# A change to a kernel

A Trainium2 kernel in Tile for eight cores. Each change is traced through the code before it is run; then its result is given, and at the end why.

## The inputs

From the reference program:

~~~python
kernel_name = 'mk_cond_resid_d2_seqx_r2_c85c95'
~~~

The reference program's inputs, by name, type and shape, before any split over the cores:

~~~text
x: bfloat16 [8, 512, 512]
cond_1024: bfloat16 [8, 512]
L0_cond_base_layer: bfloat16 [512, 512]
L0_cond_w1: bfloat16 [512, 512]
L0_cond_b1: bfloat16 [512]
L0_cond_w2: bfloat16 [512, 8192]
L0_cond_b2: bfloat16 [8192]
L0_cond_ln_g: bfloat16 [512]
L0_cond_ln_b: bfloat16 [512]
L1_cond_router_W: bfloat16 [1024, 8]
L1_cond_router_bias: bfloat16 [8]
L1_cond_w1: bfloat16 [512, 1024]
L1_cond_w3: bfloat16 [512, 1024]
L1_cond_w2: bfloat16 [1024, 512]
L1_cond_W1e: bfloat16 [8, 512, 512]
L1_cond_W2e: bfloat16 [8, 512, 512]
~~~

## The kernel

This version passes the check below.

~~~python
import concourse.bass as bass
from concourse import mybir
from concourse.masks import make_identity
from concourse.kernels.custom_comms.mesh import (
    tile_mesh_allgather_device,
    tile_mesh_einops_device,
)
BF = mybir.dt.bfloat16
F32 = mybir.dt.float32
ACT = mybir.ActivationFunctionType
ALU = mybir.AluOpType
AX = mybir.AxisListType
ALL = ("core_a", "core_b", "hbm")
GROUPS = [list(range(8))]
P = 128
C = 512
NE = 8
def input_shard_spec():
    return {
        "x": (ALL, None, None),
        "L0_cond_w2": (None, ALL),
        "L0_cond_b2": (ALL,),
    }
def kernel(tc, ins, outs):
    nc = tc.nc
    out = outs[0]
    from contextlib import ExitStack
    with ExitStack() as st:
        wp = st.enter_context(tc.tile_pool(name="w", bufs=1))
        kp = st.enter_context(tc.tile_pool(name="k", bufs=1))
        sp = st.enter_context(tc.tile_pool(name="s", bufs=2))
        psum = bass.MemoryType.PSUM
        psx = st.enter_context(tc.tile_pool(name="psx", bufs=4, space=psum))
        psa = st.enter_context(tc.tile_pool(name="psa", bufs=2, space=psum))
        pid = nc.vector.partition_id()
        cond = kp.tile([8, C], BF, name="cond")
        nc.sync.dma_start(cond[:], ins["cond_1024"][:, :])
        lng = kp.tile([P, 4], BF, name="lng")
        lnb = kp.tile([P, 4], BF, name="lnb")
        b1 = kp.tile([P, 4], BF, name="b1")
        nc.scalar.dma_start(lng[:], ins["L0_cond_ln_g"][:].rearrange("(p k) -> p k", k=4))
        nc.scalar.dma_start(lnb[:], ins["L0_cond_ln_b"][:].rearrange("(p k) -> p k", k=4))
        nc.scalar.dma_start(b1[:], ins["L0_cond_b1"][:].rearrange("(p k) -> p k", k=4))
        w1c = wp.tile([P, 4, C], BF, name="w1c")
        nc.sync.dma_start(w1c[:], ins["L0_cond_w1"][:, :].rearrange("(p k) i -> p k i", k=4))
        w2c = wp.tile([P, 4, 1024], BF, name="w2c")
        nc.sync.dma_start(w2c[:], ins["L0_cond_w2"][:, :].rearrange("(p k) i -> p k i", k=4))
        b2c = kp.tile([8, 1024], BF, name="b2c")
        nc.scalar.dma_start(b2c[:], ins["L0_cond_b2"][:].partition_broadcast(8))
        x_tok = kp.tile([P, 4, C], BF, name="x_tok")
        nc.sync.dma_start(x_tok[:], ins["x"][0].rearrange("(a p) c -> p a c", p=P))
        base = wp.tile([P, 4, C], BF, name="base")
        nc.sync.dma_start(base[:], ins["L0_cond_base_layer"][:, :].rearrange("(a p) c -> p a c", p=P))
        rW = wp.tile([P, 8, NE], BF, name="rW")
        nc.scalar.dma_start(rW[:], ins["L1_cond_router_W"][:, :].rearrange("(a p) e -> p a e", p=P))
        rb = kp.tile([P, NE], BF, name="rb")
        nc.scalar.dma_start(rb[:], ins["L1_cond_router_bias"][:].partition_broadcast(P))
        w1 = wp.tile([P, 4, 1024], BF, name="w1")
        w3 = wp.tile([P, 4, 1024], BF, name="w3")
        w2 = wp.tile([P, 8, C], BF, name="w2")
        nc.sync.dma_start(w1[:], ins["L1_cond_w1"][:, :].rearrange("(a p) e -> p a e", p=P))
        nc.sync.dma_start(w3[:], ins["L1_cond_w3"][:, :].rearrange("(a p) e -> p a e", p=P))
        nc.sync.dma_start(w2[:], ins["L1_cond_w2"][:, :].rearrange("(a p) e -> p a e", p=P))
        W1e, W2e = [], []
        for e in range(NE):
            t1 = wp.tile([P, 4, C], BF, name=f"W1e{e}")
            nc.sync.dma_start(t1[:], ins["L1_cond_W1e"][e].rearrange("(a p) h -> p a h", p=P))
            t2 = wp.tile([P, 4, C], BF, name=f"W2e{e}")
            nc.sync.dma_start(t2[:], ins["L1_cond_W2e"][e].rearrange("(a p) h -> p a h", p=P))
            W1e.append(t1)
            W2e.append(t2)
        ident = kp.tile([P, P], BF, name="ident")
        make_identity(nc, ident[:])
        ident2 = kp.tile([P, P], BF, name="ident2")
        nc.vector.tensor_scalar(ident2[:], ident[:], 2.0, None, op0=ALU.mult)
        st6 = kp.tile([8, 6], F32, name="st6")
        nc.vector.bn_stats(st6[:], cond[:])
        mv = kp.tile([8, 2], F32, name="mv")
        nc.vector.bn_aggr(mv[:], st6[:])
        rstd = kp.tile([8, 1], F32, name="rstd")
        vareps = kp.tile([8, 1], F32, name="vareps")
        mhalf = kp.tile([8, 1], F32, name="mhalf")
        nc.gpsimd.memset(mhalf[:], -0.5)
        nc.vector.tensor_scalar(vareps[:], mv[:, 1:2], 1e-5, None, op0=ALU.add)
        nc.gpsimd.tensor_tensor(rstd[:], vareps[:], mhalf[:], op=ALU.pow)
        ln = kp.tile([8, C], BF, name="ln")
        nc.vector.tensor_scalar(ln[:], cond[:], mv[:, 0:1], rstd[:], op0=ALU.subtract, op1=ALU.mult)
        pt = psa.tile([P, 4, 8], BF, name="pt", tag="psA")
        for k in range(4):
            nc.tensor.transpose(pt[:, k, :], ln[:, k::4], ident[0:8, 0:8])
        aeT = kp.tile([P, 4, 8], BF, name="aeT")
        lngf = kp.tile([P, 4], F32, name="lngf")
        lnbf = kp.tile([P, 4], F32, name="lnbf")
        b1f = kp.tile([P, 4], F32, name="b1f")
        nc.vector.tensor_copy(lngf[:], lng[:])
        nc.vector.tensor_copy(lnbf[:], lnb[:])
        nc.vector.tensor_copy(b1f[:], b1[:])
        for k in range(4):
            nc.vector.tensor_scalar(aeT[:, k, :], pt[:, k, :], lngf[:, k : k + 1], lnbf[:, k : k + 1],
                                    op0=ALU.mult, op1=ALU.add)
        ph = psa.tile([P, 4, 8], F32, name="ph", tag="psB")
        for i in range(4):
            for k in range(4):
                nc.tensor.matmul(ph[:, i, :], lhsT=w1c[:, k, i::4], rhs=aeT[:, k, :], start=k == 0, stop=k == 3)
        hT = kp.tile([P, 4, 8], BF, name="hT")
        for i in range(4):
            nc.scalar.activation(hT[:, i, :], ph[:, i, :], ACT.Gelu, bias=b1f[:, i : i + 1])
        mine = kp.tile([8, 1024], BF, name="mine")
        for n in range(2):
            px = psa.tile([8, C], F32, name="px", tag="psA")
            for i in range(4):
                nc.tensor.matmul(px[:], lhsT=hT[:, i, :], rhs=w2c[:, i, n * C : (n + 1) * C], start=i == 0, stop=i == 3)
            nc.vector.tensor_add(mine[:, n * C : (n + 1) * C], px[:], b2c[:, n * C : (n + 1) * C])
        xw = kp.tile([8, 1024], BF, name="xw")
        tile_mesh_einops_device(tc, xw[:], mine[:], rearrange="R S c -> S R c", replica_groups=GROUPS)
        ptc = psa.tile([P, 4, 8], BF, name="ptc", tag="psB")
        for k in range(4):
            nc.tensor.transpose(ptc[:, k, :], cond[:, k * P : (k + 1) * P], ident[0:8, 0:8])
        condT = kp.tile([P, 4, 8], BF, name="condT")
        nc.vector.tensor_copy(condT[:], ptc[:])
        condB = kp.tile([P, 4, P], BF, name="condB")
        nc.vector.tensor_copy(condB[:], condT[:, :, bass.ds(pid, 1)].to_broadcast([P, 4, P]))
        xT = kp.tile([P, 4, C], BF, name="xT")
        for k in range(4):
            ptx = psa.tile([P, C], BF, name="ptx", tag="psA")
            for a in range(4):
                nc.tensor.transpose(ptx[:, a * P : (a + 1) * P], x_tok[:, a, k * P : (k + 1) * P], ident[:])
            if k % 2:
                nc.scalar.copy(xT[:, k, :], ptx[:])
            else:
                nc.vector.tensor_copy(xT[:, k, :], ptx[:])
        px1 = []
        for j in range(4):
            t = psx.tile([P, C], F32, name="px1", tag="psx")
            for k in range(4):
                nc.tensor.matmul(t[:], lhsT=base[:, k, j * P : (j + 1) * P], rhs=xT[:, k, :], start=k == 0, stop=False)
            nc.tensor.matmul(t[:], lhsT=ident2[:], rhs=xT[:, j, :], start=False, stop=False)
            px1.append(t)
        pab = psa.tile([P, 8, 8], BF, name="pab", tag="psA")
        for r in range(8):
            nc.tensor.transpose(pab[:, r, :], xw[:, r::8], ident[0:8, 0:8])
        ab = kp.tile([P, 8, 8], BF, name="ab")
        nc.vector.tensor_copy(ab[:], pab[:].rearrange("p r s -> p s r"))
        pu = psa.tile([8, C], F32, name="pu", tag="psB")
        for s in range(4):
            nc.tensor.matmul(pu[:], lhsT=ab[:, s, :], rhs=xT[:, s, :], start=s == 0, stop=s == 3)
        pbT = psa.tile([8, 4, P], BF, name="pbT", tag="psA")
        for s in range(4):
            nc.tensor.transpose(pbT[:, s, :], ab[:, 4 + s, :], ident[:])
        bT = kp.tile([8, 4, P], BF, name="bT")
        nc.vector.tensor_copy(bT[:], pbT[:])
        uT = kp.tile([8, C], BF, name="uT")
        nc.vector.tensor_copy(uT[:], pu[:])
        x1T = kp.tile([P, 4, C], BF, name="x1T")
        for j in range(4):
            nc.tensor.matmul(px1[j][:], lhsT=bT[:, j, :], rhs=uT[:], start=False, stop=True)
            if j % 2:
                nc.scalar.copy(x1T[:, j, :], px1[j][:])
            else:
                nc.vector.tensor_copy(x1T[:, j, :], px1[j][:])
        x1 = kp.tile([P, 4, C], BF, name="x1")
        for a in range(4):
            ptx = psa.tile([P, C], BF, name="ptx1", tag="psA")
            for k in range(4):
                nc.tensor.transpose(ptx[:, k * P : (k + 1) * P], x1T[:, k, a * P : (a + 1) * P], ident[:])
            if a % 2:
                nc.scalar.copy(x1[:, a, :], ptx[:])
            else:
                nc.vector.tensor_copy(x1[:, a, :], ptx[:])
        pl = psa.tile([P, 4, NE], F32, name="pl", tag="psB")
        for a in range(4):
            for k in range(4):
                nc.tensor.matmul(pl[:, a, :], lhsT=x1T[:, k, a * P : (a + 1) * P], rhs=rW[:, k, :], start=k == 0, stop=False)
            for k in range(4):
                nc.tensor.matmul(pl[:, a, :], lhsT=condB[:, k, :], rhs=rW[:, 4 + k, :], start=False, stop=k == 3)
        sg = kp.tile([P, 4, NE], F32, name="sg")
        nc.scalar.activation(sg[:], pl[:], ACT.Sigmoid)
        bc = lambda ap: ap.unsqueeze(2).to_broadcast([P, 4, NE])
        rb4 = rb[:].unsqueeze(1).to_broadcast([P, 4, NE])
        iow = kp.tile([P, NE], F32, name="iow")
        for e in range(NE):
            nc.gpsimd.memset(iow[:, e : e + 1], float(NE - e))
        iow4 = iow[:].unsqueeze(1).to_broadcast([P, 4, NE])
        sel = kp.tile([P, 4, NE], F32, name="sel")
        nc.vector.tensor_tensor(sel[:], sg[:], rb4, op=ALU.add)
        masks, sv = [], []
        for i in range(2):
            m = kp.tile([P, 4], F32, name=f"m{i}")
            nc.vector.tensor_reduce(m[:], sel[:], axis=AX.X, op=ALU.max)
            eq = kp.tile([P, 4, NE], F32, name=f"eq{i}")
            nc.vector.tensor_tensor(eq[:], sel[:], bc(m[:]), op=ALU.is_equal)
            nc.vector.tensor_tensor(eq[:], eq[:], iow4, op=ALU.mult)
            nc.vector.tensor_reduce(m[:], eq[:], axis=AX.X, op=ALU.max)
            mk = kp.tile([P, 4, NE], F32, name=f"mk{i}")
            nc.vector.tensor_tensor(mk[:], eq[:], bc(m[:]), op=ALU.is_equal)
            if i == 0:
                nc.vector.scalar_tensor_tensor(sel[:], mk[:], -1e30, sel[:], op0=ALU.mult, op1=ALU.add)
            v = kp.tile([P, 4], F32, name=f"v{i}")
            nc.vector.tensor_tensor(eq[:], mk[:], sg[:], op=ALU.mult)
            nc.vector.tensor_reduce(v[:], eq[:], axis=AX.X, op=ALU.add)
            masks.append(mk)
            sv.append(v)
        den = kp.tile([P, 4], F32, name="den")
        ok = kp.tile([P, 4], F32, name="ok")
        rec = kp.tile([P, 4], F32, name="rec")
        nc.vector.tensor_tensor(den[:], sv[0][:], sv[1][:], op=ALU.add)
        nc.vector.tensor_scalar(ok[:], den[:], 1e-9, None, op0=ALU.is_gt)
        nc.vector.tensor_scalar(den[:], den[:], 1e-9, None, op0=ALU.add)
        nc.vector.reciprocal(rec[:], den[:])
        gs = []
        for i in range(2):
            g = kp.tile([P, 4], F32, name=f"g{i}")
            nc.vector.tensor_tensor(g[:], sv[i][:], rec[:], op=ALU.mult)
            nc.vector.scalar_tensor_tensor(g[:], g[:], -0.5, ok[:], op0=ALU.add, op1=ALU.mult)
            nc.vector.tensor_scalar(g[:], g[:], 0.5, None, op0=ALU.add)
            gs.append(g)
        comb = kp.tile([P, 4, NE], F32, name="comb")
        tmp = kp.tile([P, 4, NE], F32, name="tmp")
        nc.vector.tensor_tensor(comb[:], masks[0][:], bc(gs[0][:]), op=ALU.mult)
        nc.vector.tensor_tensor(tmp[:], masks[1][:], bc(gs[1][:]), op=ALU.mult)
        nc.vector.tensor_tensor(comb[:], comb[:], tmp[:], op=ALU.add)
        g = kp.tile([P, 8, C], BF, name="g")
        for j in range(8):
            pA = psa.tile([P, C], F32, name="pA", tag="psA")
            pB = psa.tile([P, C], F32, name="pB", tag="psB")
            for k in range(4):
                nc.tensor.matmul(pA[:], lhsT=w1[:, k, j * P : (j + 1) * P], rhs=x1T[:, k, :], start=k == 0, stop=k == 3)
            for k in range(4):
                nc.tensor.matmul(pB[:], lhsT=w3[:, k, j * P : (j + 1) * P], rhs=x1T[:, k, :], start=k == 0, stop=k == 3)
            sA = sp.tile([P, C], BF, name="sA")
            nc.scalar.activation(sA[:], pA[:], ACT.Silu)
            nc.vector.tensor_tensor(g[:, j, :], sA[:], pB[:], op=ALU.mult)
        acc = kp.tile([P, 4, C], F32, name="acc")
        for e in range(NE):
            he = sp.tile([P, 4, C], BF, name="he")
            for j in range(4):
                pA = psa.tile([P, C], F32, name="pA2", tag="psA")
                for k in range(4):
                    nc.tensor.matmul(pA[:], lhsT=W1e[e][:, k, j * P : (j + 1) * P], rhs=x1T[:, k, :], start=k == 0, stop=k == 3)
                nc.scalar.activation(he[:, j, :], pA[:], ACT.Gelu)
            for a in range(4):
                pB = psa.tile([P, C], F32, name="pB2", tag="psB")
                for j in range(4):
                    nc.tensor.matmul(pB[:], lhsT=he[:, j, a * P : (a + 1) * P], rhs=W2e[e][:, j, :], start=j == 0, stop=j == 3)
                if e == 0:
                    nc.vector.tensor_scalar(acc[:, a, :], pB[:], comb[:, a, e : e + 1], None, op0=ALU.mult)
                else:
                    nc.vector.scalar_tensor_tensor(acc[:, a, :], pB[:], comb[:, a, e : e + 1], acc[:, a, :], op0=ALU.mult, op1=ALU.add)
        for a in range(4):
            pB = psx.tile([P, C], F32, name="pO", tag="psx")
            for j in range(8):
                nc.tensor.matmul(pB[:], lhsT=g[:, j, a * P : (a + 1) * P], rhs=w2[:, j, :], start=j == 0, stop=j == 7)
            nc.vector.tensor_tensor(acc[:, a, :], pB[:], acc[:, a, :], op=ALU.add)
            o = sp.tile([P, C], BF, name="o")
            nc.vector.scalar_tensor_tensor(o[:], acc[:, a, :], 1.0 / 3.0, x1[:, a, :], op0=ALU.mult, op1=ALU.add)
            every = sp.tile([P, 8, C], BF, name="every")
            tile_mesh_allgather_device(tc, every[:], o[:], "R p f -> S p R f", replica_groups=GROUPS)
            nc.sync.dma_start(
                out[:, a * P : (a + 1) * P, :].rearrange("r p c -> p r c"), every[:])
~~~

## The check

Each version is built for the chip and then run in the instruction-level simulator with its race detector on. The run must end, and the outputs must be finite and agree with the reference within bounds. A version can fail by a data race, a semaphore race, a deadlock, NaN or inf, wrong values, a read of memory that it has not written, or a refusal by the build. The simulator fills memory that was never written with NaN and refuses most reads of bytes that still belong to an earlier tile. Tile gives a tile its slot at its first write; tiles of one tag take their slots in the order in which the code first writes them, while other ready work may be reordered; a deadlock over slots is found when the kernel is built.

## Change 1, to the kernel above

~~~diff
--- before.py
+++ after.py
@@ -7,6 +7,7 @@
 )
 BF = mybir.dt.bfloat16
 F32 = mybir.dt.float32
+I32 = mybir.dt.int32
 ACT = mybir.ActivationFunctionType
 ALU = mybir.AluOpType
 AX = mybir.AxisListType
@@ -30,26 +31,31 @@
         kp = st.enter_context(tc.tile_pool(name="k", bufs=1))
         sp = st.enter_context(tc.tile_pool(name="s", bufs=2))
         psum = bass.MemoryType.PSUM
-        psx = st.enter_context(tc.tile_pool(name="psx", bufs=4, space=psum))
-        psa = st.enter_context(tc.tile_pool(name="psa", bufs=2, space=psum))
+        psA = st.enter_context(tc.tile_pool(name="psA", bufs=2, space=psum))
+        psO = st.enter_context(tc.tile_pool(name="psO", bufs=2, space=psum))
+        psT = st.enter_context(tc.tile_pool(name="psT", bufs=2, space=psum))
+        upx = ExitStack()
+        psB = upx.enter_context(tc.tile_pool(name="psB", bufs=2, space=psum))
+        early = ExitStack()
+        ep = early.enter_context(tc.tile_pool(name="early", bufs=1))
         pid = nc.vector.partition_id()
-        cond = kp.tile([8, C], BF, name="cond")
+        cond = ep.tile([8, C], BF, name="cond")
         nc.sync.dma_start(cond[:], ins["cond_1024"][:, :])
-        lng = kp.tile([P, 4], BF, name="lng")
-        lnb = kp.tile([P, 4], BF, name="lnb")
-        b1 = kp.tile([P, 4], BF, name="b1")
+        lng = ep.tile([P, 4], BF, name="lng")
+        lnb = ep.tile([P, 4], BF, name="lnb")
+        b1 = ep.tile([P, 4], BF, name="b1")
         nc.scalar.dma_start(lng[:], ins["L0_cond_ln_g"][:].rearrange("(p k) -> p k", k=4))
         nc.scalar.dma_start(lnb[:], ins["L0_cond_ln_b"][:].rearrange("(p k) -> p k", k=4))
         nc.scalar.dma_start(b1[:], ins["L0_cond_b1"][:].rearrange("(p k) -> p k", k=4))
-        w1c = wp.tile([P, 4, C], BF, name="w1c")
+        w1c = ep.tile([P, 4, C], BF, name="w1c")
         nc.sync.dma_start(w1c[:], ins["L0_cond_w1"][:, :].rearrange("(p k) i -> p k i", k=4))
-        w2c = wp.tile([P, 4, 1024], BF, name="w2c")
+        w2c = ep.tile([P, 4, 1024], BF, name="w2c")
         nc.sync.dma_start(w2c[:], ins["L0_cond_w2"][:, :].rearrange("(p k) i -> p k i", k=4))
-        b2c = kp.tile([8, 1024], BF, name="b2c")
+        b2c = ep.tile([8, 1024], BF, name="b2c")
         nc.scalar.dma_start(b2c[:], ins["L0_cond_b2"][:].partition_broadcast(8))
-        x_tok = kp.tile([P, 4, C], BF, name="x_tok")
+        x_tok = ep.tile([P, 4, C], BF, name="x_tok")
         nc.sync.dma_start(x_tok[:], ins["x"][0].rearrange("(a p) c -> p a c", p=P))
-        base = wp.tile([P, 4, C], BF, name="base")
+        base = ep.tile([P, 4, C], BF, name="base")
         nc.sync.dma_start(base[:], ins["L0_cond_base_layer"][:, :].rearrange("(a p) c -> p a c", p=P))
         rW = wp.tile([P, 8, NE], BF, name="rW")
         nc.scalar.dma_start(rW[:], ins["L1_cond_router_W"][:, :].rearrange("(a p) e -> p a e", p=P))
@@ -73,6 +79,15 @@
         make_identity(nc, ident[:])
         ident2 = kp.tile([P, P], BF, name="ident2")
         nc.vector.tensor_scalar(ident2[:], ident[:], 2.0, None, op0=ALU.mult)
+        ones = kp.tile([P, P], BF, name="ones")
+        nc.gpsimd.memset(ones[:], 1.0)
+        tri = kp.tile([P, P], BF, name="tri")
+        nc.gpsimd.affine_select(out=tri[:], in_=ones[:], compare_op=ALU.is_gt, fill=0.0, base=0,
+                                pattern=[[1, P]], channel_multiplier=-1)
+        ioti = kp.tile([P, C], I32, name="ioti")
+        nc.gpsimd.iota(ioti[:], pattern=[[1, C]], base=0, channel_multiplier=0)
+        iot = kp.tile([P, C], F32, name="iot")
+        nc.gpsimd.tensor_copy(iot[:], ioti[:])
         st6 = kp.tile([8, 6], F32, name="st6")
         nc.vector.bn_stats(st6[:], cond[:])
         mv = kp.tile([8, 2], F32, name="mv")
@@ -83,9 +98,9 @@
         nc.gpsimd.memset(mhalf[:], -0.5)
         nc.vector.tensor_scalar(vareps[:], mv[:, 1:2], 1e-5, None, op0=ALU.add)
         nc.gpsimd.tensor_tensor(rstd[:], vareps[:], mhalf[:], op=ALU.pow)
-        ln = kp.tile([8, C], BF, name="ln")
+        ln = ep.tile([8, C], BF, name="ln")
         nc.vector.tensor_scalar(ln[:], cond[:], mv[:, 0:1], rstd[:], op0=ALU.subtract, op1=ALU.mult)
-        pt = psa.tile([P, 4, 8], BF, name="pt", tag="psA")
+        pt = psT.tile([P, 4, 8], BF, name="pt", tag="t")
         for k in range(4):
             nc.tensor.transpose(pt[:, k, :], ln[:, k::4], ident[0:8, 0:8])
         aeT = kp.tile([P, 4, 8], BF, name="aeT")
@@ -98,31 +113,31 @@
         for k in range(4):
             nc.vector.tensor_scalar(aeT[:, k, :], pt[:, k, :], lngf[:, k : k + 1], lnbf[:, k : k + 1],
                                     op0=ALU.mult, op1=ALU.add)
-        ph = psa.tile([P, 4, 8], F32, name="ph", tag="psB")
+        ph = psT.tile([P, 4, 8], F32, name="ph", tag="t")
         for i in range(4):
             for k in range(4):
                 nc.tensor.matmul(ph[:, i, :], lhsT=w1c[:, k, i::4], rhs=aeT[:, k, :], start=k == 0, stop=k == 3)
         hT = kp.tile([P, 4, 8], BF, name="hT")
         for i in range(4):
             nc.scalar.activation(hT[:, i, :], ph[:, i, :], ACT.Gelu, bias=b1f[:, i : i + 1])
-        mine = kp.tile([8, 1024], BF, name="mine")
+        mine = ep.tile([8, 1024], BF, name="mine")
         for n in range(2):
-            px = psa.tile([8, C], F32, name="px", tag="psA")
+            px = psT.tile([8, C], F32, name="px", tag="t")
             for i in range(4):
                 nc.tensor.matmul(px[:], lhsT=hT[:, i, :], rhs=w2c[:, i, n * C : (n + 1) * C], start=i == 0, stop=i == 3)
             nc.vector.tensor_add(mine[:, n * C : (n + 1) * C], px[:], b2c[:, n * C : (n + 1) * C])
-        xw = kp.tile([8, 1024], BF, name="xw")
+        xw = ep.tile([8, 1024], BF, name="xw")
         tile_mesh_einops_device(tc, xw[:], mine[:], rearrange="R S c -> S R c", replica_groups=GROUPS)
-        ptc = psa.tile([P, 4, 8], BF, name="ptc", tag="psB")
+        ptc = psT.tile([P, 4, 8], BF, name="ptc", tag="t")
         for k in range(4):
             nc.tensor.transpose(ptc[:, k, :], cond[:, k * P : (k + 1) * P], ident[0:8, 0:8])
         condT = kp.tile([P, 4, 8], BF, name="condT")
         nc.vector.tensor_copy(condT[:], ptc[:])
         condB = kp.tile([P, 4, P], BF, name="condB")
         nc.vector.tensor_copy(condB[:], condT[:, :, bass.ds(pid, 1)].to_broadcast([P, 4, P]))
-        xT = kp.tile([P, 4, C], BF, name="xT")
+        xT = ep.tile([P, 4, C], BF, name="xT")
         for k in range(4):
-            ptx = psa.tile([P, C], BF, name="ptx", tag="psA")
+            ptx = psT.tile([P, C], BF, name="ptx", tag="t")
             for a in range(4):
                 nc.tensor.transpose(ptx[:, a * P : (a + 1) * P], x_tok[:, a, k * P : (k + 1) * P], ident[:])
             if k % 2:
@@ -131,20 +146,20 @@
                 nc.vector.tensor_copy(xT[:, k, :], ptx[:])
         px1 = []
         for j in range(4):
-            t = psx.tile([P, C], F32, name="px1", tag="psx")
+            t = (psA if j < 2 else psB).tile([P, C], F32, name="px1", tag="AABB"[j])
             for k in range(4):
                 nc.tensor.matmul(t[:], lhsT=base[:, k, j * P : (j + 1) * P], rhs=xT[:, k, :], start=k == 0, stop=False)
             nc.tensor.matmul(t[:], lhsT=ident2[:], rhs=xT[:, j, :], start=False, stop=False)
             px1.append(t)
-        pab = psa.tile([P, 8, 8], BF, name="pab", tag="psA")
+        pab = psT.tile([P, 8, 8], BF, name="pab", tag="t")
         for r in range(8):
             nc.tensor.transpose(pab[:, r, :], xw[:, r::8], ident[0:8, 0:8])
         ab = kp.tile([P, 8, 8], BF, name="ab")
         nc.vector.tensor_copy(ab[:], pab[:].rearrange("p r s -> p s r"))
-        pu = psa.tile([8, C], F32, name="pu", tag="psB")
+        pu = psT.tile([8, C], F32, name="pu", tag="t")
         for s in range(4):
             nc.tensor.matmul(pu[:], lhsT=ab[:, s, :], rhs=xT[:, s, :], start=s == 0, stop=s == 3)
-        pbT = psa.tile([8, 4, P], BF, name="pbT", tag="psA")
+        pbT = psT.tile([8, 4, P], BF, name="pbT", tag="t")
         for s in range(4):
             nc.tensor.transpose(pbT[:, s, :], ab[:, 4 + s, :], ident[:])
         bT = kp.tile([8, 4, P], BF, name="bT")
@@ -160,14 +175,14 @@
                 nc.vector.tensor_copy(x1T[:, j, :], px1[j][:])
         x1 = kp.tile([P, 4, C], BF, name="x1")
         for a in range(4):
-            ptx = psa.tile([P, C], BF, name="ptx1", tag="psA")
+            ptx = psT.tile([P, C], BF, name="ptx1", tag="t")
             for k in range(4):
                 nc.tensor.transpose(ptx[:, k * P : (k + 1) * P], x1T[:, k, a * P : (a + 1) * P], ident[:])
             if a % 2:
                 nc.scalar.copy(x1[:, a, :], ptx[:])
             else:
                 nc.vector.tensor_copy(x1[:, a, :], ptx[:])
-        pl = psa.tile([P, 4, NE], F32, name="pl", tag="psB")
+        pl = psT.tile([P, 4, NE], F32, name="pl", tag="t")
         for a in range(4):
             for k in range(4):
                 nc.tensor.matmul(pl[:, a, :], lhsT=x1T[:, k, a * P : (a + 1) * P], rhs=rW[:, k, :], start=k == 0, stop=False)
@@ -183,7 +198,8 @@
         iow4 = iow[:].unsqueeze(1).to_broadcast([P, 4, NE])
         sel = kp.tile([P, 4, NE], F32, name="sel")
         nc.vector.tensor_tensor(sel[:], sg[:], rb4, op=ALU.add)
-        masks, sv = [], []
+        mk2 = kp.tile([P, 2, 4, NE], F32, name="mk2")
+        sv, wsel = [], []
         for i in range(2):
             m = kp.tile([P, 4], F32, name=f"m{i}")
             nc.vector.tensor_reduce(m[:], sel[:], axis=AX.X, op=ALU.max)
@@ -191,14 +207,14 @@
             nc.vector.tensor_tensor(eq[:], sel[:], bc(m[:]), op=ALU.is_equal)
             nc.vector.tensor_tensor(eq[:], eq[:], iow4, op=ALU.mult)
             nc.vector.tensor_reduce(m[:], eq[:], axis=AX.X, op=ALU.max)
-            mk = kp.tile([P, 4, NE], F32, name=f"mk{i}")
-            nc.vector.tensor_tensor(mk[:], eq[:], bc(m[:]), op=ALU.is_equal)
+            mk = mk2[:, i]
+            wsel.append(m)
+            nc.vector.tensor_tensor(mk, eq[:], bc(m[:]), op=ALU.is_equal)
             if i == 0:
-                nc.vector.scalar_tensor_tensor(sel[:], mk[:], -1e30, sel[:], op0=ALU.mult, op1=ALU.add)
+                nc.vector.scalar_tensor_tensor(sel[:], mk, -1e30, sel[:], op0=ALU.mult, op1=ALU.add)
             v = kp.tile([P, 4], F32, name=f"v{i}")
-            nc.vector.tensor_tensor(eq[:], mk[:], sg[:], op=ALU.mult)
+            nc.vector.tensor_tensor(eq[:], mk, sg[:], op=ALU.mult)
             nc.vector.tensor_reduce(v[:], eq[:], axis=AX.X, op=ALU.add)
-            masks.append(mk)
             sv.append(v)
         den = kp.tile([P, 4], F32, name="den")
         ok = kp.tile([P, 4], F32, name="ok")
@@ -214,15 +230,66 @@
             nc.vector.scalar_tensor_tensor(g[:], g[:], -0.5, ok[:], op0=ALU.add, op1=ALU.mult)
             nc.vector.tensor_scalar(g[:], g[:], 0.5, None, op0=ALU.add)
             gs.append(g)
-        comb = kp.tile([P, 4, NE], F32, name="comb")
-        tmp = kp.tile([P, 4, NE], F32, name="tmp")
-        nc.vector.tensor_tensor(comb[:], masks[0][:], bc(gs[0][:]), op=ALU.mult)
-        nc.vector.tensor_tensor(tmp[:], masks[1][:], bc(gs[1][:]), op=ALU.mult)
-        nc.vector.tensor_tensor(comb[:], comb[:], tmp[:], op=ALU.add)
-        g = kp.tile([P, 8, C], BF, name="g")
+        mcat = kp.tile([P, 4, 2, NE], BF, name="mcat")
+        nc.vector.tensor_tensor(mcat[:, :, 0, :], mk2[:, 0], mk2[:, 1], op=ALU.add)
+        lt = kp.tile([P, 2, 4, NE], F32, name="lt")
+        for i in range(2):
+            nc.vector.tensor_tensor(lt[:, i], iow4, bc(wsel[i][:]), op=ALU.is_lt)
+        nc.vector.tensor_tensor(mcat[:, :, 1, :], lt[:, 0], lt[:, 1], op=ALU.add)
+        pp = psT.tile([P, 4, NE], F32, name="pp", tag="t")
+        for h in range(2):
+            for a in (2 * h, 2 * h + 1):
+                nc.tensor.matmul(pp[:, a, :], lhsT=tri[:], rhs=mcat[:, a, 0, :], start=True, stop=False)
+                if a % 2:
+                    nc.tensor.matmul(pp[:, a, :], lhsT=ones[:], rhs=mcat[:, a - 1, 0, :], start=False, stop=False)
+                nc.tensor.matmul(pp[:, a, :], lhsT=ones[:], rhs=mcat[:, 2 * h, 1, :], start=False, stop=False)
+                nc.tensor.matmul(pp[:, a, :], lhsT=ones[:], rhs=mcat[:, 2 * h + 1, 1, :], start=False, stop=True)
+        pc = psT.tile([1, 2, 2, NE], F32, name="pc", tag="t")
+        for h in range(2):
+            nc.tensor.matmul(pc[:, h], lhsT=ones[:, 0:1], rhs=mcat[:, 2 * h], start=True, stop=False)
+            nc.tensor.matmul(pc[:, h], lhsT=ones[:, 0:1], rhs=mcat[:, 2 * h + 1], start=False, stop=True)
+        row = kp.tile([1, 2, 2, NE], I32, name="row")
+        nc.vector.tensor_scalar(row[:, 0], pc[:, :, 0, :], 1.0, None, op0=ALU.max)
+        nc.vector.tensor_copy(row[:, 1], pc[:, :, 1, :])
+        sm = kp.tile([P, 2, 4, NE], F32, name="sm")
+        for i in range(2):
+            nc.vector.tensor_tensor(sm[:, i], mk2[:, i], pp[:], op=ALU.mult)
+        slot = kp.tile([P, 2, 4], F32, name="slot")
+        nc.vector.tensor_reduce(slot[:], sm[:], axis=AX.X, op=ALU.add)
+        why = "counts and exclusive prefix sums of 256 tokens' two choices: within [1, 256] and [0, 512] by construction"
+        ET = mybir.EngineType
+        flat = row[:].rearrange("p b h e -> p (b h e)")
+        _, cnt = nc.values_load_multi_w_load_instructions(
+            flat[:, 0:16], engines=(ET.PE, ET.Activation), min_val=1, max_val=256,
+            skip_runtime_bounds_check_because=why)
+        _, bas = nc.values_load_multi_w_load_instructions(
+            flat[:, 16:32], engines=(ET.DVE, ET.Activation), min_val=0, max_val=512,
+            skip_runtime_bounds_check_because=why)
+        msp, msa = [], []
+        for q in range(16):
+            msp.append(nc.tensor.move_shape([nc.tensor.shape_register(q)], [[(1, cnt[q])]]))
+            msa.append(nc.scalar.move_shape([nc.scalar.shape_register(q)], [[(1, cnt[q]), (256, 2)]]))
+        nosync = mybir.DependencyInfo(mybir.DependencyClass.NoSync, mybir.DependencyReason.DATA)
+        def after(inst, ms):
+            tc.add_manual_dep(inst.ins, ms.ins.name, nosync, reason="reads the shape register")
+        Pm, Pg = [], []
+        for a in range(4):
+            u = [sp.tile([P, C], BF, name=f"u{i}") for i in range(2)]
+            for i in range(2):
+                nc.vector.tensor_scalar(u[i][:], iot[:], slot[:, i, a : a + 1], gs[i][:, a : a + 1],
+                                        op0=ALU.is_equal, op1=ALU.mult)
+            pg = kp.tile([P, C], BF, name=f"Pg{a}")
+            nc.vector.tensor_tensor(pg[:], u[0][:], u[1][:], op=ALU.add)
+            pm = kp.tile([P, C], BF, name=f"Pm{a}")
+            nc.vector.tensor_scalar(pm[:], pg[:], 0.0, None, op0=ALU.is_gt)
+            Pg.append(pg)
+            Pm.append(pm)
+        early.close()
+        lp = st.enter_context(tc.tile_pool(name="late", bufs=1, reuse_waits="tile"))
+        g = lp.tile([P, 8, C], BF, name="g")
         for j in range(8):
-            pA = psa.tile([P, C], F32, name="pA", tag="psA")
-            pB = psa.tile([P, C], F32, name="pB", tag="psB")
+            pA = psA.tile([P, C], F32, name="pA", tag="A")
+            pB = psB.tile([P, C], F32, name="pB", tag="B")
             for k in range(4):
                 nc.tensor.matmul(pA[:], lhsT=w1[:, k, j * P : (j + 1) * P], rhs=x1T[:, k, :], start=k == 0, stop=k == 3)
             for k in range(4):
@@ -230,30 +297,82 @@
             sA = sp.tile([P, C], BF, name="sA")
             nc.scalar.activation(sA[:], pA[:], ACT.Silu)
             nc.vector.tensor_tensor(g[:, j, :], sA[:], pB[:], op=ALU.mult)
-        acc = kp.tile([P, 4, C], F32, name="acc")
-        for e in range(NE):
-            he = sp.tile([P, 4, C], BF, name="he")
-            for j in range(4):
-                pA = psa.tile([P, C], F32, name="pA2", tag="psA")
-                for k in range(4):
-                    nc.tensor.matmul(pA[:], lhsT=W1e[e][:, k, j * P : (j + 1) * P], rhs=x1T[:, k, :], start=k == 0, stop=k == 3)
-                nc.scalar.activation(he[:, j, :], pA[:], ACT.Gelu)
-            for a in range(4):
-                pB = psa.tile([P, C], F32, name="pB2", tag="psB")
-                for j in range(4):
-                    nc.tensor.matmul(pB[:], lhsT=he[:, j, a * P : (a + 1) * P], rhs=W2e[e][:, j, :], start=j == 0, stop=j == 3)
-                if e == 0:
-                    nc.vector.tensor_scalar(acc[:, a, :], pB[:], comb[:, a, e : e + 1], None, op0=ALU.mult)
-                else:
-                    nc.vector.scalar_tensor_tensor(acc[:, a, :], pB[:], comb[:, a, e : e + 1], acc[:, a, :], op0=ALU.mult, op1=ALU.add)
-        for a in range(4):
-            pB = psx.tile([P, C], F32, name="pO", tag="psx")
-            for j in range(8):
-                nc.tensor.matmul(pB[:], lhsT=g[:, j, a * P : (a + 1) * P], rhs=w2[:, j, :], start=j == 0, stop=j == 7)
-            nc.vector.tensor_tensor(acc[:, a, :], pB[:], acc[:, a, :], op=ALU.add)
+        def finish(a, ps):
             o = sp.tile([P, C], BF, name="o")
-            nc.vector.scalar_tensor_tensor(o[:], acc[:, a, :], 1.0 / 3.0, x1[:, a, :], op0=ALU.mult, op1=ALU.add)
+            nc.vector.scalar_tensor_tensor(o[:], ps[:], 1.0 / 3.0, x1[:, a, :], op0=ALU.mult, op1=ALU.add)
             every = sp.tile([P, 8, C], BF, name="every")
             tile_mesh_allgather_device(tc, every[:], o[:], "R p f -> S p R f", replica_groups=GROUPS)
             nc.sync.dma_start(
                 out[:, a * P : (a + 1) * P, :].rearrange("r p c -> p r c"), every[:])
+        upx.close()
+        psY = st.enter_context(tc.tile_pool(name="psY", bufs=1, space=psum, reuse_waits="tile"))
+        pys = [psY.tile([P, 2, 256], F32, name=f"py{i}") for i in range(2)]
+        for t in pys:
+            nc.vector.memset(t[:], 0.0)
+        xg = []
+        for h in range(2):
+            t = lp.tile([P, 4, 768], BF, name=f"xg{h}")
+            nc.gpsimd.memset(t[:, :, 512:768], 0.0)
+            for k in range(4):
+                pt2 = psT.tile([P, C], F32, name="pgat", tag="t")
+                for a in (2 * h, 2 * h + 1):
+                    nc.tensor.matmul(pt2[:], lhsT=x1[:, a, k * P : (k + 1) * P], rhs=Pm[a][:], start=a % 2 == 0, stop=a % 2 == 1)
+                if k % 2:
+                    nc.scalar.copy(t[:, k, 0:512], pt2[:])
+                else:
+                    nc.vector.tensor_copy(t[:, k, 0:512], pt2[:])
+            xg.append(t)
+        def shared_down(a):
+            ps = psO.tile([P, C], F32, name="po", tag="o")
+            for j in range(8):
+                nc.tensor.matmul(ps[:], lhsT=g[:, j, a * P : (a + 1) * P], rhs=w2[:, j, :], start=j == 0, stop=False)
+            return ps
+        for h in range(2):
+            po = [shared_down(2 * h), shared_down(2 * h + 1)]
+            yT = [lp.tile([P, 2, 768], BF, name=f"yT{h}{c}") for c in range(2)]
+            for e in range(NE):
+                q = h * NE + e
+                b = bas[q]
+                xe = sp.tile([P, 4, 256], BF, name="xe")
+                nc.vector.tensor_copy(xe[:], xg[h][:, :, bass.ds(b, 256)])
+                he = sp.tile([P, 4, 256], BF, name="he")
+                rp, ra = nc.tensor.shape_register(q), nc.scalar.shape_register(q)
+                for jp in range(2):
+                    ph2 = psA.tile([P, 2, 256], F32, name="ph2", tag="A")
+                    for jj in range(2):
+                        j = 2 * jp + jj
+                        for k in range(4):
+                            after(nc.tensor.matmul(ph2[:, jj, :].shape_from_register(rp), lhsT=W1e[e][:, k, j * P : (j + 1) * P],
+                                             rhs=xe[:, k, :].shape_from_register(rp), start=k == 0, stop=k == 3), msp[q])
+                    after(nc.scalar.activation(he[:, 2 * jp : 2 * jp + 2, :].shape_from_register(ra),
+                                               ph2[:].shape_from_register(ra), ACT.Gelu), msa[q])
+                for cp in range(2):
+                    py = pys[cp]
+                    for cc in range(2):
+                        ct = 2 * cp + cc
+                        for j in range(4):
+                            after(nc.tensor.matmul(py[:, cc, :].shape_from_register(rp), lhsT=W2e[e][:, j, ct * P : (ct + 1) * P],
+                                             rhs=he[:, j, :].shape_from_register(rp), start=j == 0, stop=j == 3), msp[q])
+                    if cp:
+                        nc.vector.tensor_copy(yT[cp][:, :, bass.ds(b, 256)], py[:])
+                    else:
+                        nc.scalar.copy(yT[cp][:, :, bass.ds(b, 256)], py[:])
+            GT = kp.tile([P, 4, 2, P], BF, name=f"GT{h}")
+            pgt = psT.tile([P, 4, 2, P], BF, name="pgt", tag="t")
+            for i in range(4):
+                for a in range(2):
+                    nc.tensor.transpose(pgt[:, i, a, :], Pg[2 * h + a][:, i * P : (i + 1) * P], ident[:])
+            nc.scalar.copy(GT[:], pgt[:])
+            y = lp.tile([P, 4, C], BF, name=f"y{h}")
+            for i in range(4):
+                pty = psT.tile([P, C], BF, name="pty", tag="t")
+                for ct in range(4):
+                    nc.tensor.transpose(pty[:, ct * P : (ct + 1) * P], yT[ct // 2][:, ct % 2, i * P : (i + 1) * P], ident[:])
+                if i % 2:
+                    nc.scalar.copy(y[:, i, :], pty[:])
+                else:
+                    nc.vector.tensor_copy(y[:, i, :], pty[:])
+            for a in range(2):
+                for i in range(4):
+                    nc.tensor.matmul(po[a][:], lhsT=GT[:, i, a, :], rhs=y[:, i, :], start=False, stop=i == 3)
+                finish(2 * h + a, po[a])
~~~

### Trace

1. Hunks in order.
 - `I32` is added.
 - PSUM pools become psA, psO, psT and psB (2 bufs each), with psB in `upx` and an SBUF pool `early` in its own ExitStack.
 - Conditioning tiles, x_tok, base, ln, mine, xw and xT move to `ep`.
 - Constants `ones`, `tri`, `ioti` and `iot` are added.
 - PSUM tags are renamed to "t", "A" and "B".
 - Router masks go into `mk2`, and `wsel` keeps the winner index.
 - `comb` is replaced by counts, bases, slots, register loads, shape registers and Pg/Pm.
 - `early` closes and `late` opens.
 - The dense expert loop is replaced by a gathered one with dynamic lengths; psB closes and psY opens; `finish` holds the allgather.

2. PSUM space. Each tag takes 2 banks: 2+2+2+2 = 8. After `upx.close()`, `py0` and `py1` are [P,2,256] F32 = 2048 bytes, one bank each, in psB's place. `pgt` is 4·2·128·2 = 2048 bytes; `pgat` and `po` are 2048; `pty` is 1024. No tile exceeds a bank and the peak is 8.

3. SBUF space in bytes per partition.
 - wp: 65536 for the experts, 24576 for w1, w3 and w2, 128 for rW: about 90 KB.
 - kp: x1T and x1 8192, iota pair 4096, Pg/Pm 8192, GT 4096, condB and four P×P tiles 2048, small ones about 4.5 KB: near 31 KB.
 - sp: u 4096, sA 2048, o 2048, every 16384, xe 4096, he 4096 = 32768.
 - lp: g 8192, xg 12288, yT 12288, y 8192 = 40960, over early's 33 KB.

 The sum is near 195 KB against about 208 KiB usable, a margin well beyond 5 KiB. Scratch inside the mesh helpers is not printed.

4. Are early tiles read after `early.close()`? Last reads: cond in the `ptc` transposes; base and xT in px1 and `pu`; xw in `pab`; mine in the einops; b1 in `b1f`. All precede the close. The late tiles lie over bytes that a mesh send reads (`mine`) and peers wrote (`xw`). `reuse_waits="tile"` names a wait per tile, and `pab` reads all of xw, so the arrivals come before its release. `early` is the newest SBUF pool and `upx` the newest PSUM pool, so both closes are stack-ordered.

5. Slot order on tag "t". pab takes one slot and pu the other; pbT needs pab's, freed by the copy to `ab`, which also feeds pu. pbT is freed by `bT`, pu by `uT`; neither waits on a later tile. px1 holds A,A,B,B until the x1T copies and needs only bT and uT. pp and pc hold both slots until `sm` and `row`, whose inputs are then present. psO: two `po` per half, freed by `finish`; the second half's `shared_down` comes later in the code. No cycle.

6. Prefix arithmetic. `affine_select` with value i − p, `is_gt`: tri[p,i]=1 for p<i, so `lhsT=tri` gives an exclusive prefix over tokens. For a=1, `ones` with mcat[:,0,0] adds the previous tile; for a=3 it adds tile 2. Does `lt` give the base? iow = 8−e and m ends as 8−e_sel, so `is_lt` holds when e > e_sel; summed over 256 tokens and two choices this is the count of choices in lower experts. `wsel` holds m, overwritten by the second reduce before `lt`. mcat values 0, 1, 2 are exact in bf16 and sums to 512 exact in fp32.

7. Accumulation bits. In `pp`, four groups share a bank but run one after another: each `start=True` clears bits and keeps data, and earlier groups receive nothing more, as the Trainium skill's PSUM page states for a zero region. The same holds for `pc`, `ph2` and `py`. `po` opens with j==0 and stays open across many matmuls, but nothing else writes its bank, so the later `start=False` adds.

8. Registers. `row[:,0]` is counts clamped to at least 1, and `row[:,1]` bases; "b h e" flattens to q = h·8+e, matching `q = h * NE + e`. cnt goes to PE and Activation, where `move_shape` uses it; bas goes to DVE and Activation, where the xe copy and the yT copies use it. Distinct choices bound cnt by 256, and b by 512. How many value or shape registers an engine holds, the Trainium skill does not say; 32 values live on Activation.

9. Shape-register use. `after` adds an edge from each matmul or activation to the `move_shape` on the same engine: `msp` on PE, `msa` on scalar. Each register is written once, so no rewrite hazards arise. The activation shape (1,cnt),(256,2) visits columns 0..cnt−1 at both 256-offsets, and he and ph2 share that stride; either dimension order pairs the same elements. The matmul writes the first cnt columns of each 256 block.

10. Are unwritten bytes read? ph2 and he past cnt stay unwritten, but their readers stop at cnt. `py[:]` is read whole: `nc.vector.memset(t[:], 0.0)` filled both banks, so the tail is zero or an earlier expert's value. xe reads xg[b:b+256]: 0..511 come from the pgat copies and 512..767 from the gpsimd memset; the largest end is 768, the width.

11. yT trips, assumed counts 60, 0, 70 first. e=0: b=0 writes 0..255, good in 0..59. e=1: cnt clamped to 1, b=60, writes 60..315, one misplaced result at 60. e=2: b=60 overwrites from 60. So each tail is covered by the next expert. Last: b7+cnt7 = 512 ≤ b7+256, so 0..511 is written throughout. If cnt7 is 0, b=512 and it touches 512..767 only. yT0 is written only by scalar and yT1 only by vector, in loop order; no reordering of overlapping writes within a tracked tile.

12. Gather and scatter. u = (iot == slot)·gate; Pg sums two distinct slots; `is_gt 0.0` recovers the 0/1 mask, as the gate is a positive sigmoid ratio. pgat: x1 (token×channel) with Pm gives channel×slot. GT transposes Pg to slot×token; y transposes yT to slot×channel; both index i consistently, and ct = 2cp+cc matches `yT[ct // 2][:, ct % 2]`. po then holds shared plus gated experts, scaled by 1/3 with x1 added: the earlier formula. The added bf16 rounding of gates and y is small.

13. Operand rules. `sm` takes one PSUM input; PSUM memset is fp32; GpSimd work (memset, affine_select, iota, copy) stays in SBUF; transposes write bf16 tiles with bf16 inputs in even contiguous runs. pys memsets wait for the last pB readers through psY's tile reuse.

14. Neighbouring collectives. One einops and four allgathers keep their order a=0..3, and `every` and `o` keep two buffers. The helpers' bodies are not printed, so their inner protocol stays open; its arguments have not changed.

15. Weighing: no step reached a fault. The riskiest access is the whole read of `py[:]` after a register-length write, closed by `nc.vector.memset(t[:], 0.0)`, with the misplaced tails closed by the ascending `b`. What remains open is register capacity and builder acceptance of shape registers. The forecast is a pass.

Verdict before the run: it passes the check (chance of passing: 82 in 100).

### Result

The version passed the check.

## Why change 1 passed

A near version read memory that it had not written, or went out of bounds:

~~~text
concourse.bass_interp.WorkerFailure: Worker process crashed during simulation: 1 (exit code 1), 2 (exit code 1), 3 (exit code 1), 4 (exit code 1), 5 (exit code 1), 6 (exit code 1), 7 (exit code 1), 8 (exit code 1)
Worker 1 raised RuntimeError: Attempt to read data for psum tensor py_948 (id: 52) accessed memory that's potentially conflicting with
- pB_844 (line 291, id: 37)
(The other workers' errors are in this exception's `raised`, and on stderr.)
~~~

From that version to this one:

~~~diff
--- before.py
+++ after.py
@@ -33,7 +33,8 @@
         psum = bass.MemoryType.PSUM
         psA = st.enter_context(tc.tile_pool(name="psA", bufs=2, space=psum))
-        psB = st.enter_context(tc.tile_pool(name="psB", bufs=2, space=psum))
         psO = st.enter_context(tc.tile_pool(name="psO", bufs=2, space=psum))
         psT = st.enter_context(tc.tile_pool(name="psT", bufs=2, space=psum))
+        upx = ExitStack()
+        psB = upx.enter_context(tc.tile_pool(name="psB", bufs=2, space=psum))
         early = ExitStack()
         ep = early.enter_context(tc.tile_pool(name="early", bufs=1))
@@ -304,4 +305,9 @@
             nc.sync.dma_start(
                 out[:, a * P : (a + 1) * P, :].rearrange("r p c -> p r c"), every[:])
+        upx.close()
+        psY = st.enter_context(tc.tile_pool(name="psY", bufs=1, space=psum, reuse_waits="tile"))
+        pys = [psY.tile([P, 2, 256], F32, name=f"py{i}") for i in range(2)]
+        for t in pys:
+            nc.vector.memset(t[:], 0.0)
         xg = []
         for h in range(2):
@@ -342,5 +348,5 @@
                                                ph2[:].shape_from_register(ra), ACT.Gelu), msa[q])
                 for cp in range(2):
-                    py = psB.tile([P, 2, 256], F32, name="py", tag="B")
+                    py = pys[cp]
                     for cc in range(2):
                         ct = 2 * cp + cc
~~~

The easiest place to break is the copy of `py[:]`. The down-projection matmuls write only the first `cnt[q]` columns of each 256-column half, through `.shape_from_register(rp)`. Then `nc.vector.tensor_copy(yT[cp][:, :, bass.ds(b, 256)], py[:])`, or the scalar copy, reads all 512 columns.

In the near version `py` was a fresh tile for each expert and each `cp` from `psB`, under the tag "B" that `pB` had used. Its tail therefore still held `pB`'s bytes, and the message names exactly that pair: reading `py_948` meets `pB_844`.

Here `upx.close()` ends psB. `psY` gives two lasting tiles, and `nc.vector.memset(t[:], 0.0)` writes both whole before the first expert. `py = pys[cp]` keeps the same tiles through all 16 trips, so the tail is zero or an earlier expert's value.

The rule comes from the check and the message: for most reads, these copies among them, every byte read must have been written in the present tile. Tail values reach yT but are harmless. The next expert starts at b + count and overwrites them, and columns from 512 up are not read. `start=j == 0` overwrites the memset zeros, as the Trainium skill's PSUM page states.

The trace in hindsight. The forecast was right. Step 10 decided it, with `memset` named as the line that fills both banks before the whole read, and step 11 showed that the tails are overwritten. The counts recompute: 8 banks at peak, 32768 bytes for sp, 40960 for lp, and 768 as xg's largest end.

Steps 4 and 13 rest on a guess at what `reuse_waits="tile"` does, and step 14 on the unprinted helper bodies. The pass settles the doubts of step 8 for the builder and simulator: the 16 shape registers and 32 loaded values on Activation are accepted. A chip run is not run.

To carry over. When a matmul's width comes from a shape register but its PSUM tile is read whole, check who wrote the columns past the count in that same tile. A fresh slot per trip leaves the earlier tile's bytes there; a lasting tile that is filled once does not.
